# A change to a kernel

A Trainium2 kernel in raw Bass. Each change is traced through the code before it is run; then its result is given, and at the end why.

## The inputs

From the reference program:

~~~python
kernel_name = 'mk_flamingo_gated_d2_seqx_r8_b63ef2'
~~~

The reference program's inputs, by name, type and shape:

~~~text
x: float32 [8, 256, 256]
ctx_2048: float32 [8, 64, 256]
g_xattn: float32 [2]
g_ffn: float32 [2]
L0_xattn_Wq: float32 [256, 256]
L0_xattn_Wg: float32 [256, 256]
L0_xattn_bg: float32 [256]
L0_xattn_Wkv: float32 [512, 256]
L0_xattn_Wo: float32 [256, 256]
L0_ffn_router_w: float32 [8, 256]
L0_ffn_w_gate: float32 [8, 256, 176]
L0_ffn_w_up: float32 [8, 256, 176]
L0_ffn_w_down: float32 [8, 176, 256]
L0_ffn_sw_gate: float32 [256, 704]
L0_ffn_sw_up: float32 [256, 704]
L0_ffn_sw_down: float32 [704, 256]
L0_ffn_shared_gate_w: float32 [256]
L1_xattn_Wq: float32 [256, 256]
L1_xattn_bq: float32 [256]
L1_xattn_Wkv: float32 [256, 512]
L1_xattn_bkv: float32 [512]
L1_xattn_Wp: float32 [256, 256]
L1_xattn_bp: float32 [256]
L1_ffn_router_w: float32 [16, 256]
L1_ffn_gate_w: float32 [16, 176, 256]
L1_ffn_up_w: float32 [16, 176, 256]
L1_ffn_down_w: float32 [16, 256, 176]
L1_ffn_shared_gate_w: float32 [704, 256]
L1_ffn_shared_up_w: float32 [704, 256]
L1_ffn_shared_down_w: float32 [256, 704]
L1_ffn_se_gate_w: float32 [1, 256]
~~~

## The kernel

This version passes the check below. Parts that the changes do not touch are left out, as marked.

~~~python
import math
from contextlib import ExitStack
import concourse.bass as bass
from concourse import mybir
F32 = mybir.dt.float32
F16 = mybir.dt.float16
I16 = mybir.dt.int16
I32 = mybir.dt.int32
U32 = mybir.dt.uint32
ACT = mybir.ActivationFunctionType
ALU = mybir.AluOpType
AX = mybir.AxisListType.X
P = 128
D = 256
C = D // P
# ... lines 16 to 23 left out
class Count:
    def __init__(self, sem, start):
        self.sem, self.start = sem, start
def gated_flamingo(nc, a, out):
    T = a["x"].shape[0]
    NT = T // P
# ... lines 30 to 34 left out
    EG = a["gu0"].shape[2]
    EI = EG // 2
# ... lines 37 to 42 left out
    E = (a["gu0"].shape[0], a["gu1"].shape[0])
    TOPK = (2, 4)
    NG = tuple(((T * TOPK[l] + E[l] * (P - 1)) // P + 1) // 2 for l in range(2))
    NS = tuple(2 * n for n in NG)
    PK = tuple(D + E[l] for l in range(2))
    HW = 16.0
    xw = [nc.dram_tensor(f"token_table_{l}", [T + P, PK[l]], F32, kind="Internal").ap() for l in range(2)]
    ys = [nc.dram_tensor(f"slot_table_{l}", [NS[l] * P, D], F32, kind="Internal").ap() for l in range(2)]
    with ExitStack() as ctx:
        def sb(name, shape, dt=F32):
            return ctx.enter_context(nc.sbuf_tensor("sb_" + name, shape, dt))
        def sem(name):
            return ctx.enter_context(nc.semaphore(name))
        PS = ctx.enter_context(nc.psum_tensor("PS", [P, 8, 512], F32))
        x_sb = sb("x_sb", [P, NT, D])
# ... lines 58 to 69 left out
        wqp = sb("wqp", [P, 2, C, 2 * D], F16)
        wkv = sb("wkv", [P, 2, C, 2 * D], F16)
        rw = [sb(f"rw{l}", [P, 2, C, E[l] + 1], F16) for l in range(2)]
        ctxT = sb("ctxT_hl", [P, 2, C, CTX], F16)
        EXP_COLS = 16 * (2 * C * EG + 2 * 2 * D)
        region = sb("region", [P, EXP_COLS], F16)
        reg32 = region[:, :].bitcast(F32)
        half = EXP_COLS // 2
        GU = (region[:, half:half + 8 * 4 * EG // 1].rearrange("p (e h c n) -> p e h c n", e=8, h=2, c=C),
              region[:, 0:16 * 4 * EG].rearrange("p (e h c n) -> p e h c n", e=16, h=2, c=C))
        DN = (region[:, half + 8 * 4 * EG:EXP_COLS].rearrange("p (e h c n) -> p e h c n", e=8, h=2, c=2),
              region[:, 16 * 4 * EG:EXP_COLS].rearrange("p (e h c n) -> p e h c n", e=16, h=2, c=2))
        sgu = sb("sgu", [P, 2, C, SG], F16)
        sdn = sb("sdn", [P, 2, SFULL + 1, D], F16)
        stg = sb("stg", [P, 4, 2 * EG])
# ... lines 85 to 110 left out
        low32 = reg32[:, 6144:half // 2].rearrange("p (r n) -> p r n", n=512)
# ... lines 112 to 115 left out
        bg = reg32[0:LO_ROW + 1, 5700:5700 + D]
        bg_hi = reg32[0:LO_ROW + 1, 5956:5956 + D // 2].bitcast(F16)
# ... lines 118 to 126 left out
        place = sb("place", [P, 4, NT], U32)
        idf32 = w0_as_f32[:, 2400:2400 + max(NS)]
        bst2 = sb("bst2", [P, 2, 2, 16])
        tga = sb("tga", [P, 2])
# ... lines 131 to 164 left out
        def at_least(eng, s, base, n):
            if isinstance(base, int) and base + n <= 0:
                return
            assert isinstance(base, int) or n > 0, "a wait on a register's value has to be positive"
            if isinstance(s, Count):
                s, n = s.sem, n + s.start
            if isinstance(base, int):
                if base + n > 0:
                    eng.wait_ge(s, base + n)
            else:
                eng.wait_ge(s, base + n)
# ... lines 176 to 178 left out
        brow32 = xnf[0:LO_ROW + 1, 0:3, :]
        brow_hi = xnf[0:LO_ROW + 1, 4:6, :].rearrange("p t d -> p (t d)").bitcast(F16)[:, 0:3 * D].rearrange("p (n d) -> p n d", d=D)
        w0f, w1f, ctxf = reg32[:, 0:2560], reg32[:, 2560:4608], reg32[:, 4608:5632]
        w0v = w0f.rearrange("p (c n) -> p c n", c=C)
        W0_PARTS = (slice(2 * D, 4 * D), slice(0, 2 * D), slice(4 * D, 5 * D))
        w1v = w1f.rearrange("p (c n) -> p c n", c=C)
        rwf = [reg32[:, 5632:5632 + C * 9], reg32[:, 5664:5664 + C * 17]]
        def inside(base, s, lo, hi):
            return not isinstance(base, int) or lo <= base + s < hi
        def bc(ap, n):
            return ap.unsqueeze(len(ap.shape)).broadcast_to(list(ap.shape) + [n])
        kv_ps = sem("kv_ps"); kv_parts = sem("kv_parts"); kv_k = sem("kv_k"); kv_kh = sem("kv_kh")
        kv_kl = sem("kv_kl"); sum_ps = sem("sum_ps"); sum_f = sem("sum_f"); sum_hi = sem("sum_hi")
        nm_ready = sem("nm_ready"); rows_ready = sem("rows_ready")
        a_xn = sem("a_xn"); a_xT = sem("a_xT"); a_xh = sem("a_xh"); a_xl = sem("a_xl"); a_qg = sem("a_qg")
        a_act = sem("a_act"); a_phi = sem("a_phi"); a_phih = sem("a_phih"); a_phil = sem("a_phil")
        a_nd = sem("a_nd"); a_og = sem("a_og"); a_ogT = sem("a_ogT"); a_ogh = sem("a_ogh")
        a_ogl = sem("a_ogl"); a_out = sem("a_out"); a_x = sem("a_x")
        la_e, la_r, la_phi, la_att, la_og = (low32[:, i] for i in range(5))
        la_t = (low32[:, 5], low32[:, 6])
        la_z = sm[:, 0:2, :]
        la_x = [(wkh[:, 2 * u], wkh[:, 2 * u + 1]) for u in range(2)]
        la_ph, la_pl, la_oh, la_ol = (wkh[:, 4 + i] for i in range(4))
        def stats(*tiles):
            nc.vector.drain()
            for n, t in enumerate(tiles):
                nc.vector.bn_stats(bst[:, n, :], x_sb[:, t, :])
            nc.vector.drain()
            for n, t in enumerate(tiles):
                nc.vector.bn_aggr(mv[:, t, :], bst[:, n, :])
        def stats_end(first, end):
# ... lines 210 to 216 stand in the diff
                for n, (i, j) in enumerate(HL):
                    last = nc.tensor.matmul(out_, lhs(i, c), rhs(j, c), start=(c == 0 and n == 0 and not begun),
                                            stop=(c == C - 1 and n == 2 and not more))
            return last
        def bias_rows(out_, rows, skip=False):
            return nc.tensor.matmul(out_, ones_h[:, :], rows, start=False, stop=True, skip_group_check=skip)
        KSH = SFULL + 1
        BLK = T // 512
        NSH = BLK * KSH
        HALF = KSH
        HR = 4
        def both(name, *first):
            s = sem(name)
            return Count(s, 0), Count(s, first[0])
        r_xn = both("r_xn", NT // 2)
        r_xT = both("r_xT", NT // 2)
        r_xh = both("r_xh", NT // 2)
        r_xl = both("r_xl", NT // 2)
        r_lg = both("r_lg", NT // 2)
        r_lgc = both("r_lgc", NT // 2)
        r_xd = both("r_xd", NT // 2)
        r_nm = both("r_nm", 1)
        r_shift = both("r_shift", 1)
        r_exp = both("r_exp", 1)
        r_sel = both("r_sel", 1)
        r_wd = both("r_wd", 1)
        r_count = both("r_count", 1)
        r_past = both("r_past", 1)
        r_texp = both("r_texp", 1)
        r_slots = both("r_slots", 1)
        r_rows = both("r_rows", TOPK[0])
        r_list = both("r_list", 1)
        r_numbers = both("r_numbers", 1)
        r_ids = both("r_ids", 1)
        r_place = both("r_place", 1)
        r_tiles = both("r_tiles", 1)
        stored = both("stored", 16 * (NT // 2))
        wstored = both("wstored", 32)
        s_gu = both("s_gu", NSH)
        s_silu = both("s_silu", NSH)
        s_h = both("s_h", NSH)
        s_hh = both("s_hh", NSH)
        s_hl = both("s_hl", NSH)
        s_d = both("s_d", NSH)
        s_accr = both("s_accr", BLK)
        e_xT = both("e_xT", NG[0])
        e_xh = both("e_xh", NG[0])
        e_xl = both("e_xl", NG[0])
        e_gu = both("e_gu", NG[0])
        e_silu = both("e_silu", NG[0])
        e_h = both("e_h", NG[0])
        e_hT = both("e_hT", NG[0])
        e_hh = both("e_hh", NG[0])
        e_hl = both("e_hl", NG[0])
        e_d = both("e_d", NG[0])
        e_y = both("e_y", NG[0])
        XR = 4
# ... lines 274 to 282 stand in the diff
        onehot_r = xnf_flat.bitcast(F16).rearrange("p (k r t) -> p k r t", k=4, t=NT)
        onehot_c = [w0_as_f32.bitcast(F16)[:, 0:TOPK[l] * NT * NS[l]].rearrange("p (k j t) -> p k j t", k=TOPK[l], t=NT)
                    for l in range(2)]
        numbers = [w.rearrange("p (r t) -> p r t", t=NT) for w in
# ... lines 287 to 299 stand in the diff
        wtmp = [bst2[:, u, :, :] for u in range(2)]
        def token_rows(ap, t, n, cols):
            r = t * P + (P if t >= NT // 2 else 0)
            return ap[r:r + n * P, cols].rearrange("(n p) d -> p n d", p=P)
        CHOICES = 1
        LIST_STEP = tuple(CHOICES + k + 4 for k in TOPK)
        FIRST_STEPS = tuple(max(HALF + 2, n + 1) for n in LIST_STEP)
        def route_pe(pe, l):
            n = E[l] + 1
            for j in range(NT // 2 + 1):
                if j < NT // 2:
                    at_least(pe, r_xn[l], 0, j + 1)
                    at_least(pe, r_xd[l], 0, j + 1)
                    at_least(pe, r_xl[l], 0, j - 1)
                    for c in range(C):
                        for i in range(2):
                            last = nc.tensor.transpose(PS[:, j % 2, c * TB + i * P:c * TB + (i + 1) * P],
                                                       xnf[:, 2 * j + i, c * P:(c + 1) * P], idf[:, :])
                    last.then_inc(r_xT[l].sem, 1)
                if j >= 1:
                    at_least(pe, r_xl[l], 0, j)
                    at_least(pe, r_lgc[l], 0, j - 2)
                    for i in range(2):
                        t = 2 * (j - 1) + i
                        last = mm3(PS[:, 2 + (j - 1) % 2, i * n:(i + 1) * n], lambda i, c: xnT[:, i, c, t * P:(t + 1) * P],
                                   lambda j, c: rw[l][:, j, c, :])
                    last.then_inc(r_lg[l].sem, 1)
        def counts_pe(pe, l):
            at_least(pe, r_sel[l], 0, 1)
            cnt = PS[:, 6, 0:(NT + 1) * E[l]]
            nc.tensor.matmul(cnt, tri[:, :], selm[:, :, 0:E[l]], start=True, stop=False, skip_group_check=True)
            for t in range(NT):
                last = nc.tensor.matmul(PS[:, 6, (t + 1) * E[l]:(NT + 1) * E[l]], ones_h[:, :],
                                        selm[:, t:t + 1, 0:E[l]].broadcast_to([P, NT - t, E[l]]),
                                        start=False, stop=(t == NT - 1), skip_group_check=True)
            last.then_inc(r_count[l].sem, 1)
        def list_pe(pe, l, k):
# ... lines 337 to 340 left out
            if k == TOPK[l] - 1:
# ... lines 342 to 346 left out
        def route_act(act, l):
            act.wait_ge(rstd_ready, 2 + 3 * l)
            at_least(act, r_nm[l], 0, 1)
            for j in range(NT // 2 + 1):
                if j < NT // 2:
                    t = 2 * j
                    nc.scalar.activation(xnf[:, t, :], x_sb[:, t, :], ACT.Identity, bias=nmr[:, t:t + 1],
# ... lines 354 to 358 left out
        def softmax_act(act, l):
            at_least(act, r_shift[l], 0, 1)
            nc.scalar.activation(ex[:, :, 0:E[l]], ex[:, :, 0:E[l]], ACT.Exp)
            nc.scalar.activation(sm[:, 1, :], lg[:, :, E[l]], ACT.Exp, scale=-1.0).then_inc(r_exp[l].sem, 1)
        def route_dve(dve, l):
            n = E[l]
# ... lines 365 to 367 left out
            def normalise(t):
                nc.vector.tensor_scalar(xnf[:, t, :], x_sb[:, t, :], mv[:, t, 0:1], rstd[:, t:t + 1],
# ... lines 370 to 383 left out
        def best_dve(dve, l):
            n, k_ = E[l], TOPK[l]
# ... lines 386 to 403 left out
        def best_slots(dve, l):
            n, k_ = E[l], TOPK[l]
# ... lines 406 to 412 left out
        def weights_dve(dve, l):
            n = E[l]
# ... lines 415 to 433 left out
        def bases_dve(dve, l):
            n = E[l]
# ... lines 436 to 461 left out
        def slots_dve(dve, l):
            k_ = TOPK[l]
# ... lines 464 to 467 left out
            nc.vector.tensor_copy(place[:, 0:k_, :], s_).then_inc(r_place[l].sem, 1)
# ... lines 469 to 488 left out
        def list_dve(dve, l):
            k_, n = TOPK[l], NS[l]
# ... lines 491 to 497 left out
            nc.vector.tensor_tensor(expert_of[l], bc(texpf[:, 0:n], E[l]),
                                    io[:, 0:E[l]].unsqueeze(1).broadcast_to([P, n, E[l]]), ALU.is_equal)
            if l == 1:
                stores_needed(dve)
        def stores_needed(dve):
            for u in range(2):
                nc.vector.tensor_scalar(past_f[:, u, :], sm[0:1, 5, E[1] - TOPK[1]:E[1]], 0.25, -0.625 - 0.5 * u, ALU.mult, ALU.add)
# ... lines 505 to 508 left out
        def route_part_dve(dve, l, s):
            k_ = TOPK[l]
# ... lines 511 to 523 left out
                list_dve(dve, l)
        def route_part_pe(pe, l, s):
            k_ = TOPK[l]
            if s == CHOICES + 1:
                counts_pe(pe, l)
            elif s == CHOICES + 3:
                tiles_pe(pe, l)
            elif CHOICES + 4 <= s < CHOICES + 4 + k_:
                list_pe(pe, l, s - CHOICES - 4)
        def table_dma(sp, l):
            for j in range(NT // 2):
                at_least(sp, r_xn[l], 0, j + 1)
                at_least(sp, r_xd[l], 0, j + 1)
                sp.dma_start(token_rows(xw[l], 2 * j, 2, slice(0, D)), xnf[:, 2 * j:2 * j + 2, :]).then_inc(stored[l].sem, 16)
            at_least(sp, r_wd[l], 0, 1)
            for i in range(2):
                t = i * NT // 2
                sp.dma_start(token_rows(xw[l], t, NT // 2, slice(D, PK[l])), ex[:, t:t + NT // 2, 0:E[l]])\
                    .then_inc(wstored[l].sem, 16)
        def zero_fill(sp, l):
            sp.dma_start(xw[l][T // 2:T // 2 + P, :], zero[:, 0:PK[l]]).then_inc(zeroed[l], 16)
        ZERO_PARTS = 16
        def zero_slots(sp, n):
            tiles = NS[1] // ZERO_PARTS
            sp.dma_start(ys[1][n * tiles * P:(n + 1) * tiles * P, :].rearrange("(n p) d -> n p d", p=P),
                         xw[1][T // 2:T // 2 + P, 0:D].unsqueeze(0).broadcast_to([tiles, P, D])).then_inc(table_zeroed, 16)
        def rows_dma(sp, l):
            for g in range(NG[l]):
                at_least(sp, e_y[l], 0, g + 1)
                sp.dma_start(ys[l][2 * g * P:(2 * g + 2) * P, :].rearrange("(n p) d -> p n d", p=P),
                             yb[g % 2].rearrange("p (n d) -> p n d", n=2)).then_inc(e_st[l][g % 2].sem, 16)
                if l == 0 and g % 3 == 1 and g // 3 < LOOP_ITEMS:
# ... lines 556 to 562 stand in the diff
            def gather(g):
                at_least(pl, e_h[l], 0, g + 1 - XR)
                for n in range(2):
                    nc.gpsimd.indirect_dma_start(xg[l][:, 2 * (g % XR) + n, :], None, xw[l][:, :],
                                                 bass.IndirectOffsetOnAxis(ap=ids[:, 2 * g + n:2 * g + n + 1], axis=0))\
                        .then_inc(e_ld[l][g % XR].sem, 16)
            if l == 0:
                split_items(pl, 0, FIRST_ITEMS)
            at_least(pl, r_ids[l], 0, 1)
            at_least(pl, stored[l], 0, 16 * (NT // 2))
            at_least(pl, wstored[l], 0, 32)
            pl.wait_ge(zeroed[l], 16)
            for g in range(NG[l]):
                gather(g)
                n = g - 2
                if l == 0 and n >= 0 and n // 3 < LOOP_ITEMS:
                    split_part(pl, FIRST_ITEMS + n // 3, n % 3)
        def needed_rows(pl, end):
            at_least(pl, r_place[1], 0, 1)
            pl.wait_ge(past_ready, 1)
            past = [nc.gpsimd.value_load(past_i[0:1, u, end:end + 1], min_val=0, max_val=8 * NG[1] - 16) for u in range(2)]
            for u in range(2):
                at_least(pl, e_st[1][u], past[u], 16)
                nc.gpsimd.tensor_tensor(past_seen[:, u, end:end + 1], mhalf[0:1, 0:1], mhalf[0:1, 0:1], ALU.add)
        def stored_rows(pl, l):
            at_least(pl, r_place[l], 0, 1)
            for u in range(2):
                at_least(pl, e_st[l][u], 0, 16 * len(range(u, NG[l], 2)))
        def gather_rows(pl, t):
            r = t % CR
            at_least(pl, c_used[0], 0, t + 1 - CR)
            for k in range(TOPK[0]):
# ... lines 595 to 640 stand in the diff
            return 2 if l == 1 else 1
        LOW_AT = P // 2
        DOWN_PARTS = ((P, 0, 0, 0), (P, 0, 0, 1), (P, 1, 0, 0), (LOW_AT + EREM, 0, 1, 0), (LOW_AT + EREM, 0, 1, 1))
        def ffn_pe(pe, l):
            def shared_gate_up(s):
                u, k, b = s % 2, s % KSH, s // KSH
                at_least(pe, s_h[l], 0, s - 1)
                for h in range(2 if k < SFULL else 1):
                    last = mm3(PS[:, 2 * u + h, :], lambda i, c: sgu[:, i, c, (2 * k + h) * P:(2 * k + h + 1) * P],
                               lambda j, c: xnT[:, j, c, b * 512:(b + 1) * 512])
                last.then_inc(s_gu[l].sem, 1)
            def shared_down(s):
                k, v = s % KSH, s % HR
                at_least(pe, s_hl[l], 0, s + 1)
                if k == 0:
                    at_least(pe, s_accr[l], 0, s // KSH + 1 - sums_ahead(l))
                first = shared_sums(l, s)
                for i in range(4):
                    for n, (h, j) in enumerate(HL if k < SFULL else HL[:2]):
                        last = nc.tensor.matmul(PS[:, first + i // 2, i % 2 * D:(i % 2 + 1) * D],
                                                wkh[:, HR * h + v, i * P:(i + 1) * P],
                                                sdn[:, j, k, :], start=(k == 0 and n == 0 and i % 2 == 0),
                                                stop=(k == KSH - 1 and n == 1), skip_group_check=True)
                last.then_inc(s_d[l].sem, 1)
            at_least(pe, r_lgc[l], 0, NT // 2)
            pe.wait_ge(shared_ready[l], 1)
            for s in range(FIRST_STEPS[l]):
                route_part_pe(pe, l, s)
                if s < HALF:
                    shared_gate_up(s)
                if 2 <= s < HALF + 2:
                    shared_down(s - 2)
# ... lines 673 to 677 left out
            def transposes(base, s):
                at_least(pe, e_ld[l][s % XR], base * 8, 32 * (s // XR + 1))
                for n in range(2):
                    for c in range(C):
                        last = nc.tensor.transpose(PS[:, 4 + s % 2, (2 * n + c) * P:(2 * n + c + 1) * P],
                                                   xg[l][:, 2 * (s % XR) + n, c * P:(c + 1) * P], idf[:, :])
                last.then_inc(e_xT[l].sem, 1)
            def experts(base, s):
                j = slice(2 * (base + s), 2 * (base + s) + 2) if isinstance(base, int) else bass.ds(base * 2 + 2 * s, 2)
                return nc.values_load_multi_w_load_instructions(
                    texp[0:1, j], [mybir.EngineType.PE], min_val=0, max_val=E[l] - 1,
                    skip_runtime_bounds_check_because="the table's entries are clamped to E - 1 where it is written")[1]
            def group(base, s):
                u = s % 2
                if inside(base, s, 0, NG[l] - 1):
                    transposes(base, s + 1)
                if inside(base, s, 0, NG[l]):
                    e = experts(base, s)
                    at_least(pe, e_xl[l], base, s + 1)
                    for n in range(2):
                        last = mm3(PS[:, 2 * u + n, 0:EG], lambda i, c: wkh[:, 2 * u + i, (2 * n + c) * P:(2 * n + c + 1) * P],
                                   lambda h, c: GU[l][:, bass.ds(e[n], 1), h, c, :].rearrange("p o n -> p (o n)"))
                    last.then_inc(e_gu[l].sem, 1)
                at_least(pe, e_hl[l], base, s - 1)
                if inside(base, s, 1, NG[l] + 1):
# ... lines 703 to 708 left out
                if inside(base, s, 2, NG[l] + 2):
                    e = experts(base, s - 2)
                    at_least(pe, e_y[l], base, s - 2)
                    for n in range(2):
                        for p, (r, i, c, h) in enumerate(DOWN_PARTS):
                            last = nc.tensor.matmul(PS[:, 7, n * D:(n + 1) * D],
                                                    wkh[0:r, 4 + 2 * u + i, (2 * c + n) * P:(2 * c + n + 1) * P],
                                                    DN[l][0:r, bass.ds(e[n], 1), h, c, :].rearrange("p o n -> p (o n)"),
# ... lines 717 to 719 left out
            steps(pe, NG[l] + 2, XR, XR, 3, group)
            pe.drain().then_inc(experts_used, 1)
            at_least(pe, e_h[l], 0, NG[l])
            for s in range(HALF, NSH + 2):
                if s < NSH:
# ... lines 725 to 730 left out
        def ffn_act(act, l):
# ... lines 732 to 753 left out
            def group(base, s):
                u = s % 2
                if inside(base, s, 0, NG[l] - 1):
                    high_x(base, s + 1)
                if inside(base, s, 0, NG[l]):
                    at_least(act, e_gu[l], base, s + 1)
                    at_least(act, e_h[l], base, s - 1)
                    nc.scalar.activation(wk1[:, u, 0:EG].rearrange("p (n i) -> p n i", n=2), PS[:, 2 * u:2 * u + 2, 0:EI],
                                         ACT.Silu, scale=1 / SW).then_inc(e_silu[l].sem, 1)
                if inside(base, s, 1, NG[l] + 1):
                    at_least(act, e_hT[l], base, s)
                    nc.scalar.activation(wkh[:, 6 - 2 * u, 0:2 * P], PS[:, 6, 0:2 * P], ACT.Copy)
                    nc.scalar.activation(wkh[0:EREM, 6 - 2 * u, 2 * P:4 * P], PS[0:EREM, 6, 2 * P:4 * P],
                                         ACT.Copy).then_inc(e_hh[l].sem, 1)
            at_least(act, s_d[l], 0, HALF)
            high_x(0, 0)
            steps(act, NG[l] + 1, 2, 4, 2, group)
            at_least(act, e_d[l], 0, NG[l])
            for s in range(HALF, NSH + 1):
                if s < NSH:
                    shared_silu(s)
                if s >= HALF + 1:
                    shared_high(s - 1)
                if l == 0:
                    ahead_act(act, s - HALF)
        def ffn_dve(dve, l):
            n_ = E[l]
            def shared_out(b):
                at_least(dve, s_d[l], 0, (b + 1) * KSH)
                dve.drain()
                first = shared_sums(l, b * KSH)
                for i in range(4):
                    t = 4 * b + i
                    last = nc.vector.scalar_tensor_tensor(x_sb[:, t, :], PS[:, first + i // 2, i % 2 * D:(i % 2 + 1) * D],
                                                          sgate[:, t:t + 1], x_sb[:, t, :], ALU.mult, ALU.add)
                last.then_inc(s_accr[l].sem, 1)
            def combine(t):
                r = t % CR
                at_least(dve, c_ld[r], 0, 16 * TOPK[0] * (t // CR + 1))
                for k in range(2):
                    dve.drain()
# ... lines 795 to 820 stand in the diff
                dve.drain()
                at_least(dve, s_silu[l], 0, s + 1)
                at_least(dve, s_hh[l], 0, s - 1)
                up = PS[0:r, 2 * u + 1, :] if k < SFULL else PS[SREM:2 * SREM, 2 * u, :]
                nc.vector.scalar_tensor_tensor(wk1[0:r, 2 + u, :], up, 1 / SW, wk1[0:r, u, :],
                                               ALU.mult, ALU.mult).then_inc(s_h[l].sem, 1)
            def shared_low(s):
                u, r = s % 2, (P if s % KSH < SFULL else SREM)
                at_least(dve, s_hh[l], 0, s + 1)
                at_least(dve, s_d[l], 0, s + 1 - HR)
                low = wkh[:, HR + s % HR, :] if r == P else wkh[SREM:2 * SREM, s % HR, :]
                nc.vector.tensor_tensor(low, wk1[0:r, 2 + u, :], wkh[0:r, s % HR, :],
                                        ALU.subtract).then_inc(s_hl[l].sem, 1)
            for s in range(max(HALF + 3, FIRST_STEPS[l])):
                if s == HALF + 2:
                    shared_out(0)
                route_part_dve(dve, l, s)
                if s < HALF:
                    shared_product(s)
                if 1 <= s < HALF + 1:
                    shared_low(s - 1)
            def low_x(base, s):
                at_least(dve, e_xh[l], base, s + 1)
                nc.vector.tensor_tensor(wkh[:, 2 * (s % 2) + 1, :], PS[:, 4 + s % 2, :], wkh[:, 2 * (s % 2), :],
                                        ALU.subtract).then_inc(e_xl[l].sem, 1)
                j = slice(2 * (base + s), 2 * (base + s) + 2) if isinstance(base, int) else bass.ds(base * 2 + 2 * s, 2)
                v, r = s % 2, 2 * (s % XR)
                nc.vector.tensor_tensor(wtmp[v][:, :, 0:n_], xg[l][:, r:r + 2, D:D + n_], expert_of[l][:, j, :], ALU.mult)
                dve.drain()
                nc.vector.tensor_reduce(wv[v], wtmp[v][:, :, 0:n_], AX, ALU.add)
                dve.drain()
            def group(base, s):
                u = s % 2
                if inside(base, s, 0, NG[l] - 1):
                    low_x(base, s + 1)
                if inside(base, s, 0, NG[l]):
                    at_least(dve, e_silu[l], base, s + 1)
                    for n in range(2):
                        last = nc.vector.scalar_tensor_tensor(wk1[:, 2 + u, n * EI:(n + 1) * EI], PS[:, 2 * u + n, EI:EG],
                                                              wv[u][:, n:n + 1], wk1[:, u, n * EI:(n + 1) * EI],
                                                              ALU.mult, ALU.mult)
                    last.then_inc(e_h[l].sem, 1)
                if inside(base, s, 1, NG[l] + 1):
                    at_least(dve, e_hh[l], base, s)
                    nc.vector.tensor_tensor(wkh[:, 7 - 2 * u, 0:2 * P], PS[:, 6, 0:2 * P], wkh[:, 6 - 2 * u, 0:2 * P],
                                            ALU.subtract)
                    nc.vector.tensor_tensor(wkh[LOW_AT:LOW_AT + EREM, 6 - 2 * u, 2 * P:4 * P], PS[0:EREM, 6, 2 * P:4 * P],
                                            wkh[0:EREM, 6 - 2 * u, 2 * P:4 * P], ALU.subtract).then_inc(e_hl[l].sem, 1)
                if inside(base, s, 2, NG[l] + 2):
                    at_least(dve, e_d[l], base, s - 1)
                    at_least(dve, e_st[l][u], base * 8, 16 * ((s - 2) // 2))
                    nc.vector.tensor_copy(yb[u], PS[:, 7, :]).then_inc(e_y[l].sem, 1)
            nc.vector.memset(wkh[LOW_AT - 32:LOW_AT, 4::2, 2 * P:4 * P], 0.0)
            dve.drain()
            low_x(0, 0)
            steps(dve, NG[l] + 2, XR, XR, 3, group)
            for s in range(HALF, NSH + 3):
                i = s - HALF
                if i >= KSH + 2 and (s - 2) % KSH == 0:
                    shared_out((s - 2) // KSH - 1)
                if s < NSH:
                    shared_product(s)
                if l == 0:
                    ahead_dve(dve, i)
                if HALF + 1 <= s < NSH + 1:
# ... lines 886 to 898 stand in the diff
                    if b == 0:
                        stats_end(0, EARLY)
            return combine
        p_v = sem("p_v"); p_vq = sem("p_vq"); p_vT = sem("p_vT"); p_sv = sem("p_sv"); p_wh = sem("p_wh")
        p_k = sem("p_k"); p_kq = sem("p_kq"); p_kT = sem("p_kT"); p_kd = sem("p_kd"); p_kpad = sem("p_kpad"); p_kf = sem("p_kf"); p_ks = sem("p_ks")
        q_xn = sem("q_xn"); q_xT = sem("q_xT"); q_xh = sem("q_xh"); q_xl = sem("q_xl"); q_ps = sem("q_ps")
        q_frac = sem("q_frac"); q_int = sem("q_int"); q_T = sem("q_T"); q_ready = sem("q_ready")
        h_qk = sem("h_qk"); h_max = sem("h_max"); h_exp = sem("h_exp")
        h_pT = [sem(f"h_pT{u}") for u in range(4)]; h_pv = sem("h_pv")
        o_norm = sem("o_norm"); o_T = sem("o_T"); o_hi = sem("o_hi"); o_lo = sem("o_lo"); o_y = sem("o_y"); o_x = sem("o_x")
        PAIRS = HEADS // 2
        NQ = NT * PAIRS
        AHEAD, BEHIND, LB = 2, 4, 5
        STEPS = NQ + 2 * PAIRS
        def wait_transposed(eng, n):
            if n >= 0:
                eng.wait_ge(h_pT[n % 4], 16 * (n // 4 + 1))
        GROUPS = NT // 2
        GSTEPS = 2 * PAIRS
        q_row = q_t = xn32[:, 0:2 * D]
        q_hl = xn32[:, 4 * D:6 * D].bitcast(F16).rearrange("p (h n) -> p h n", h=2)
        small = slotv
        q_ic = xn32[:, 8 * D:16 * D].bitcast(F16).rearrange("p (t n) -> p t n", t=2)[:, :, 0:4 * D]
        q_i = q_ic.rearrange("p t (h i d) -> p t h i d", i=4, d=HD)
        o_n = [xn32[:, u * D:(u + 2) * D] for u in (2, 14)]
        o_hl = xn32[:, 6 * D:8 * D].bitcast(F16).rearrange("p (h n) -> p h n", h=2)
        q_s = small[:, 2:4, :]
        o_sum = [small[:, 6 + u] for u in range(2)]
        h_nb = [small[:, 10 + u, 0:2] for u in range(3)]
        h_any = [wk1[:, u // 2, u % 2 * (CTX // 2):(u % 2 + 1) * (CTX // 2)].bitcast(F16) for u in range(6)]
        q_iT = [w.bitcast(F16).rearrange("p (g n) -> p g n", n=P) for w in
# ... lines 930 to 952 left out
        def values_act_weights(act):
            act.wait_ge(p_sv, 1)
            for c in range(C):
                last = nc.scalar.activation(wqp[:, 0, c, D:2 * D], w1v[:, c, 3 * D:4 * D], ACT.Copy,
# ... lines 957 to 984 left out
        def values_dve_weights(dve):
            dve.wait_ge(p_wh, 1)
            for c in range(C):
                nc.vector.scalar_tensor_tensor(wqp[:, 1, c, D:2 * D], w1v[:, c, 3 * D:4 * D], svw[:, c:c + 1],
                                               wqp[:, 0, c, D:2 * D], ALU.mult, ALU.subtract)
        def keys_pe_products(pe, j):
            if j > 0:
                pe.wait_ge(p_kf, j)
            for t in (2 * j, 2 * j + 1):
                bank = PS[:, 7, t % 2 * D:(t % 2 + 1) * D]
                for c in range(C):
                    for n, (i, h) in enumerate(HL):
# ... lines 997 to 1031 left out
        def keys_apart(dve):
            at_least(dve, p_kd, 0, KT)
            for u in range(2):
                at_least(dve, e_st[0][u], 0, 16 * len(range(u, NG[0], 2)))
# ... lines 1036 to 1042 left out
        def deviations_dve(dve, n, first, end):
            dve.wait_ge(rstd_ready, n)
            nc.vector.scalar_tensor_tensor(nmr[:, first:end], mv[:, first:end, 0], -1.0, rstd[:, first:end],
# ... lines 1046 to 1055 left out
        def query_products(pe, G, j):
            at_least(pe, q_xl, 0, G + 1)
            out_ = q_bank[:, j * D:(j + 1) * D]
            mm3(out_, lambda i, c: q_hl[:, i, (2 * j + c) * P:(2 * j + c + 1) * P],
                lambda i, c: wqp[:, i, c, 0:D], more=True)
# ... lines 1061 to 1098 left out
        def ahead_pe(pe, i):
            if i == 8:
                at_least(pe, e_y[0], 0, NG[0])
# ... lines 1102 to 1133 left out
        def attn1_pe(pe):
# ... lines 1135 to 1162 left out
            def project(o, j):
                at_least(pe, o_lo, 0, o + 1)
                out_ = o_bank[:, j * D:(j + 1) * D]
                mm3(out_, lambda i, c: o_hl[:, i, (2 * j + c) * P:(2 * j + c + 1) * P],
                    lambda i, c: wqp[:, i, c, D:2 * D], more=True)
# ... lines 1168 to 1170 left out
            at_least(pe, s_h[0], 0, NSH)
# ... lines 1172 to 1200 left out
        def attn1_act(act):
            def exponentials(s):
                u, pair, v = s % 3, s % PAIRS, (s // PAIRS) % 2
                wait_transposed(act, s - 4)
                if s == 2:
                    at_least(act, c_used[0], 0, NT)
# ... lines 1207 to 1215 left out
            at_least(act, s_hl[0], 0, NSH)
            at_least(act, s_d[0], 0, NSH)
# ... lines 1218 to 1234 left out
        def attn1_dve(dve, combine):
# ... lines 1236 to 1254 left out
            def update(o):
                at_least(dve, o_y, 0, o + 1)
                xt = x_sb[:, 2 * o:2 * o + 2, :].rearrange("p t d -> p (t d)")
                nc.vector.scalar_tensor_tensor(xt, o_bank, tgw[:, 1:2], xt, ALU.mult, ALU.add).then_inc(o_x, 1)
# ... lines 1259 to 1295 left out
        items = []
        gu1 = [(P, a["gu1"][e].rearrange("(c p) n -> p c n", c=C), GU[1][:, e, 0], GU[1][:, e, 1]) for e in range(E[1])]
        GU_EARLY = half // (4 * EG)
        items += gu1[:GU_EARLY]
        items += [(P, a["dn1"][e].rearrange("(c p) n -> p c n", c=2), DN[1][:, e, 0], DN[1][:, e, 1]) for e in range(E[1])]
        items += gu1[GU_EARLY:]
        EXPERTS_END = len(items)
        g = a["sgu1"].rearrange("(c p) n -> p c n", c=C)
        for n in range(4):
            cols = slice((n % 2) * (SG // 2), (n % 2 + 1) * (SG // 2))
            items.append((P, g[:, n // 2:n // 2 + 1, cols], sgu[:, 0, n // 2:n // 2 + 1, cols], sgu[:, 1, n // 2:n // 2 + 1, cols]))
        g = a["sdn1"][0:SFULL * P, :].rearrange("(c p) n -> p c n", p=P)
        for n in range(0, SFULL, 2):
            cs = slice(n, min(n + 2, SFULL))
            items.append((P, g[:, cs, :], sdn[:, 0, cs, :], sdn[:, 1, cs, :]))
        items.append((P, a["sdn1"][SFULL * P:, :].unsqueeze(1), sdn[:, 0, SFULL:SFULL + 1, :], sdn[:, 1, SFULL:SFULL + 1, :]))
        ROUNDS0 = 2 + E[0] // 2
# ... lines 1313 to 1315 left out
        def staged(n):
            rows, src = items[n][:2]
            _, c_, w_ = src.shape
            return stg[0:rows, n % 4, 0:c_ * w_].rearrange("p (c n) -> p c n", n=w_)
        def load_item(eng, n):
            eng.wait_ge(stg_split[n % 4], ROUNDS0 + n // 4)
            eng.dma_start(staged(n), items[n][1]).then_inc(stg_loaded[n % 4], 16)
        def wait_loaded(eng, n):
            eng.wait_ge(stg_loaded[n % 4], 16 * (ROUNDS0 + n // 4 + 1))
        def split_part(pl, n, part):
            rows, src, hi, lo = items[n]
# ... lines 1327 to 1336 left out
            else:
# ... lines 1338 to 1341 left out
                if n == len(items) - 1:
                    pl.drain().then_inc(shared_ready[1], 1)
        def split_turn(s):
            free = [r for r in range(NQ) if all(query_step(r, j) is None for j in (ROWS, *range(PARTS, PARTS + 4)))]
            turns = 3 * (len(items) - BEFORE_KEYS)
# ... lines 1347 to 1351 left out
        def split_items(pl, first, end):
            for n in range(first, end):
                for part in range(3):
                    split_part(pl, n, part)
        def attn1_sp(sp):
            for s in range(NQ):
                at_least(sp, h_exp, 0, 2 * s + 2)
                at_least(sp, h_pv, 0, s - 3)
                if s == 2:
                    at_least(sp, c_used[0], 0, NT)
                sp.dma_start_transpose(h_T[s % 4].rearrange("p (g n) -> p g n", n=P), h_p[s % 4]).then_inc(h_pT[s % 4], 16)
                n, part = split_turn(s - 1)
                if part == 2 and n + 4 < len(items):
                    load_item(sp, n + 4)
        @block.sync
        def _(sp):
# ... lines 1368 to 1371 left out
            sp.dma_start(x_sb[:, :, :], a["x"].rearrange("(t p) d -> p t d", p=P)).then_inc(ld_x, 16)
            sp.dma_start(g4[:, 0:2], a["g_xattn"].rearrange("(o n) -> o n", o=1).broadcast_to([P, 2])).then_inc(ld_small, 16)
            sp.dma_start(g4[:, 2:4], a["g_ffn"].rearrange("(o n) -> o n", o=1).broadcast_to([P, 2])).then_inc(ld_small, 16)
            for n, name in enumerate(("bq", "bk", "bp")):
# ... lines 1376 to 1386 left out
            def load(slot, rounds, src, cols, rows=P):
                at_least(sp, stg_split[slot], *rounds)
                sp.dma_start(stg[0:rows, slot, 0:cols].rearrange("p (c n) -> p c n", n=src.shape[-1]), src)\
# ... lines 1390 to 1398 left out
            def two_experts(base, s):
                for k in range(2):
                    e = base * 2 + 2 * s + k if isinstance(base, int) else bass.ds(base * 2 + (2 * s + k), 1)
                    ge = a["gu0"][e] if isinstance(base, int) else a["gu0"][e, :, :].rearrange("o h n -> (o h) n")
                    de = a["dn0"][e] if isinstance(base, int) else a["dn0"][e, :, :].rearrange("o h n -> (o h) n")
                    load(2 * k, (base, 2 + s), ge.rearrange("(c p) n -> p c n", c=C), 2 * EG)
                    load(2 * k + 1, (base, 2 + s), de.rearrange("(c p) n -> p c n", c=2), 2 * D)
            sp.wait_ge(zeroed[1], 16)
            for s in range(E[0] // 2):
# ... lines 1408 to 1424 left out
        def split_on_pool(pl, slot, seen, cols, hi, lo, rows=P):
            pl.wait_ge(stg_loaded[slot], seen)
            w = stg[0:rows, slot, 0:cols]
# ... lines 1428 to 1432 left out
        def split_layer0(pl):
# ... lines 1434 to 1445 left out
            split_experts0(pl, KEYS_EXPERT[2], E[0] - 2)
        def split_experts0(pl, first, end):
            for e in range(first, end):
                k, seen = e % 2, 16 * (3 + e // 2)
                split_on_pool(pl, 2 * k, seen, 2 * EG, GU[0][:, e, 0].rearrange("p c n -> p (c n)"),
# ... lines 1451 to 1453 left out
            if end == E[0]:
# ... lines 1455 to 1480 left out
        def queries(pl, G):
# ... lines 1482 to 1484 left out
            for t in (2 * G, 2 * G + 1):
                last = nc.gpsimd.tensor_scalar(q_row[:, t % 2 * D:(t % 2 + 1) * D], x_sb[:, t, :], rstd[:, t:t + 1], nmr[:, t:t + 1],
# ... lines 1487 to 1547 left out
        def _(pl):
# ... lines 1549 to 1596 left out
            def inverse_deviation(n, first=0, end=NT):
                pl.wait_ge(stats_ready, n + 1)
                nc.gpsimd.tensor_tensor(rstd[:, first:end], ve[:, first:end], mhalf[:, first:end],
# ... lines 1600 to 1603 left out
            split_experts0(pl, E[0] - 2, E[0])
# ... lines 1605 to 1611 left out
        def _(act):
# ... lines 1613 to 1617 left out
            def high_w1():
                act.wait_ge(ld_w1, 16)
                nc.scalar.activation(wqp[:, 0, :, 0:D], w1v[:, :, 0:D], ACT.Copy, scale=SW)
# ... lines 1621 to 1645 left out
            def normalise(base, s):
                at_least(act, a_xT, base, s - 1)
                for i in range(2):
                    if isinstance(base, int):
                        t = 2 * (base + s) + i
                        xt, r, m = x_sb[:, t, :], rstd[:, t:t + 1], nmr[:, t:t + 1]
                    else:
                        t = bass.ds(base * 2 + (2 * s + i), 1)
                        xt, r, m = x_sb[:, t, :].rearrange("p o d -> p (o d)"), rstd[:, t], nmr[:, t]
                    last = nc.scalar.activation(xnf[:, 2 * (s % 2) + i, :], xt, ACT.Identity, bias=m, scale=r)
# ... lines 1656 to 1698 left out
        def _(dve):
# ... lines 1700 to 1702 left out
            for n, cols in enumerate(W0_PARTS):
# ... lines 1704 to 1706 left out
            def low_w1():
                dve.wait_ge(hi_done, 5)
                nc.vector.scalar_tensor_tensor(wqp[:, 1, :, 0:D], w1v[:, :, 0:D], SW, wqp[:, 0, :, 0:D],
# ... lines 1710 to 1719 left out
                nc.vector.tensor_scalar(tga[:, :], tgw[:, 2:4], 1 / HW, None, ALU.mult)
# ... lines 1721 to 1763 left out
            def batch(s):
# ... lines 1765 to 1773 left out
                if s >= 4:
                    at_least(dve, a_out, 0, s - 3)
                    t = 2 * (s - 4)
                    xt = x_sb[:, t:t + 2, :].rearrange("p t d -> p (t d)")
                    nc.vector.scalar_tensor_tensor(xt, PS[:, 6, :], tg[:, 0:1], xt, ALU.mult, ALU.add).then_inc(a_x, 1)
# ... lines 1779 to 1816 left out
        def _(pe):
# ... lines 1818 to 1824 left out
            for t in range(KT):
# ... lines 1826 to 1835 left out
                for b in (2 * t, 2 * t + 1):
                    r = slice(SB_ * (b % 2), SB_ * (b % 2 + 1))
                    for m in range(C):
# ... lines 1839 to 1841 left out
                        for n, (i, j) in enumerate(HL):
# ... lines 1843 to 1856 left out
            def summary(base, s, i, m, k):
                b = base + s if isinstance(base, int) else bass.ds(base + s, 1)
# ... lines 1859 to 1862 left out
            def batch(s):
# ... lines 1864 to 1877 left out
                if 1 <= s < NB + 1:
                    at_least(pe, a_phil, 0, s)
                    at_least(pe, a_og, 0, s - 1)
                    for k in range(2):
                        for i in range(2):
                            for m in range(C):
                                n_ = P // HD if k else P
                                o_ = PS[:, 3 + k, (i * C + m) * n_:(i * C + m + 1) * n_]
                                for n, (h, j) in enumerate(HL):
# ... lines 1887 to 1922 left out
def laid_out(inputs):
    import numpy as np
    v = {k: np.asarray(a) for k, a in inputs.items()}
# ... lines 1926 to 1940 left out
    for l, (g, u, d) in enumerate(((v["L0_ffn_sw_gate"], v["L0_ffn_sw_up"], v["L0_ffn_sw_down"]),
# ... lines 1942 to 1951 left out
def kernel(**inputs):
# ... lines 1953 to 1957 left out
    aps = {k: nc.dram_tensor(k, v.shape, _mybir.dt.from_np(v.dtype), kind="ExternalInput").ap()
           for k, v in arrays.items()}
# ... lines 1960 to 1964 left out
~~~

## The check

Each version is built for the chip and then run in the instruction-level simulator with its race detector on. The run must end, and the outputs must be finite and agree with the reference within bounds. A version can fail by a data race, a semaphore race, a deadlock, NaN or inf, wrong values, a read of memory that it has not written, or a refusal by the build. The simulator fills memory that was never written with NaN and refuses most reads of bytes that still belong to an earlier tile.

## Change 1, to the kernel above

~~~diff
--- before.py
+++ after.py
@@ -210,7 +210,7 @@
             nc.vector.drain()
             nc.vector.tensor_scalar(ve[:, first:end], mv[:, first:end, 1], LN_EPS, None, ALU.add).then_inc(stats_ready, 1)
         EARLY = LATE = 4
-        LOW_STEP, HIGH_STEP = 8, 16
+        PAIRS_LEAD, LAST_PAIRS = 2, 16
         STATS_STEPS = (4, 8, 14)
         def mm3(out_, lhs, rhs, more=False, begun=False):
             for c in range(C):
@@ -274,9 +274,9 @@
         CR = 4
         e_ld = list(zip(*(both(f"e_ld{u}", 32 * len(range(u, NG[0], XR))) for u in range(XR))))
         e_st = list(zip(*(both(f"e_st{u}", 16 * len(range(u, NG[0], 2))) for u in range(2))))
-        c_ld, sum_ld = (list(w) for w in zip(*(both(f"c_ld{r}", 16 * TOPK[0] * NT // CR) for r in range(CR))))
-        sum_ld += [Count(sem(f"sum_ld{r}"), 0) for r in range(CR, NT // 2)]
-        high_ld = [Count(s.sem, s.start + 32 * len(range(u, NG[1], XR))) for u, s in enumerate(e_ld[1])]
+        c_ld, pair_ld = (list(w) for w in zip(*(both(f"c_ld{r}", 16 * TOPK[0] * NT // CR) for r in range(CR))))
+        pair_ld += [Count(sem(f"pair_ld{m}"), 0) for m in range(CR, 3 * CR)]
+        PAIR_SEMS = len(pair_ld)
         c_used = both("c_used", NT)
         xnf_flat = xnf[:, :, :].rearrange("p t d -> p (t d)")
         xg = [xnf_flat[:, 0:2 * XR * PK[l]].rearrange("p (r d) -> p r d", d=PK[l]) for l in range(2)]
@@ -287,13 +287,10 @@
                    (region[:, half - 5120:half - 5120 + P * NT], ctxT[:, :, :, :].rearrange("p h c n -> p (h c n)"))]
         yb = [w0_as_f32[:, 512 * u:512 * (u + 1)] for u in range(2)]
         expert_of = [w0_as_f32[:, 1024:1024 + NS[l] * E[l]].rearrange("p (j e) -> p j e", e=E[l]) for l in range(2)]
-        stg_flat = stg[:, :, :].rearrange("p s n -> p (s n)")
-        wqp32 = wqp[:, :, :, :].rearrange("p h c n -> p (h c n)").bitcast(F32)
         yr = [xnf_flat[:, r * 2 * D:(r + 1) * 2 * D].rearrange("p (k d) -> p k d", d=D) for r in range(CR)]
-        y_sum = [w[:, n * D:(n + 1) * D] for w, tiles in ((stg_flat, 8), (wqp32, 4), (xnf_flat[:, 12 * D:16 * D], 4))
-                 for n in range(tiles)]
-        y_high = [reg32[:, t * D:(t + 1) * D] for t in range(NT)]
-        y_last = [reg32[:, (NT + t) * D:(NT + t + 1) * D] for t in range(NT)]
+        GU_PLACES = E[1] * 4 * EG // 2 // D
+        first_place = [*range(0, 2 * NT, 2), *range(GU_PLACES, GU_PLACES + 2 * NT - 2, 2), 2 * NT]
+        y_pair = [reg32[:, n * D:(n + 2) * D].rearrange("p (t d) -> p t d", d=D) for n in first_place]
         past_ready = sem("past_ready")
         table_zeroed = sem("table_zeroed")
         wv = [sm[:, 12 + u, 0:2] for u in range(2)]
@@ -556,7 +553,7 @@
                     load_item(sp, FIRST_ITEMS + 4 + g // 3)
         def out_dma(sp):
             for t in range(NT):
-                at_least(sp, c_used[1], 0, t + 1)
+                at_least(sp, c_used[1], 0, t // 2 + 1)
                 at_least(sp, s_accr[1], 0, t // 4 + 1)
                 sp.dma_start(out.rearrange("(t p) d -> t p d", p=P)[t], x_sb[:, t, :]).then_inc(out_done, 16)
         def ffn_pool(pl, l):
@@ -595,46 +592,18 @@
                 nc.gpsimd.indirect_dma_start(yr[r][:, k, :], None, ys[0][:, :],
                                              bass.IndirectOffsetOnAxis(ap=place[:, k, t:t + 1], axis=0))\
                     .then_inc(c_ld[r].sem, 16)
-        def gather_tile(pl, place_, k, t, done, add=False):
-            nc.gpsimd.indirect_dma_start(place_[t], None, ys[1][:, :],
-                                         bass.IndirectOffsetOnAxis(ap=place[:, k, t:t + 1], axis=0),
-                                         compute_op=ALU.add if add else ALU.bypass).then_inc(done.sem, 16)
-        ROWS_AHEAD = 6
-        OWN_LAST = range(NT - ROWS_AHEAD, NT)
-        def write_low(pl, t):
-            gather_tile(pl, y_sum, 3, t, sum_ld[t // 2])
-        def add_low(pl, t):
-            if t % 2 == 0:
-                at_least(pl, sum_ld[t // 2], 0, 32)
-            gather_tile(pl, y_sum, 2, t, sum_ld[t // 2], add=True)
-        def write_high(pl, t):
-            gather_tile(pl, y_high, 1, t, high_ld[t // 4])
-        def add_high(pl, t):
-            if t % 4 == 0:
-                at_least(pl, high_ld[t // 4], 0, 64)
-            gather_tile(pl, y_high, 0, t, high_ld[t // 4], add=True)
-        def write_last(pl, t):
-            if t % 2 == 0:
-                at_least(pl, sum_ld[t // 2], 0, 64)
-            gather_tile(pl, y_last, 0, t, sum_ld[t // 2])
+        def pair_of(k, t):
+            return (TOPK[1] - 1 - k) * NT // 2 + t // 2
         def combine_rows(pl):
-            needed_rows(pl, 0)
-            for t in range(ROWS_AHEAD):
-                write_low(pl, t)
-            needed_rows(pl, 1)
-            for t in range(ROWS_AHEAD, NT):
-                add_low(pl, t - ROWS_AHEAD)
-                write_low(pl, t)
-            needed_rows(pl, 2)
-            for t in range(ROWS_AHEAD):
-                add_low(pl, NT - ROWS_AHEAD + t)
-                write_high(pl, t)
-            needed_rows(pl, 3)
-            for t in range(ROWS_AHEAD, NT):
-                add_high(pl, t - ROWS_AHEAD)
-                write_high(pl, t)
-            for t in OWN_LAST:
-                write_last(pl, t)
+            for k in range(TOPK[1] - 1, -1, -1):
+                needed_rows(pl, TOPK[1] - 1 - k)
+                for t in range(NT):
+                    m = pair_of(k, t)
+                    if t % 2 == 0:
+                        at_least(pl, pair_ld[m % PAIR_SEMS], 0, 32 * (m // PAIR_SEMS))
+                    nc.gpsimd.indirect_dma_start(y_pair[m][:, t % 2, :], None, ys[1][:, :],
+                                                 bass.IndirectOffsetOnAxis(ap=place[:, k, t:t + 1], axis=0))\
+                        .then_inc(pair_ld[m % PAIR_SEMS].sem, 16)
         def shared_sums(l, s):
             return 6 if l == 1 and s // KSH % 2 else 4
         def sums_ahead(l):
@@ -795,26 +764,19 @@
                     last = nc.vector.scalar_tensor_tensor(x_sb[:, t, :], yr[r][:, k, :], tga[:, 0:1],
                                                           x_sb[:, t, :], ALU.mult, ALU.add)
                 last.then_inc(c_used[0].sem, 1)
-            def add_rows(t, y):
-                return nc.vector.scalar_tensor_tensor(x_sb[:, t, :], y[t], tga[:, 1:2], x_sb[:, t, :], ALU.mult, ALU.add)
-            def combine_low(*tiles):
+            def combine_pair(m):
+                k, t = TOPK[1] - 1 - m // (NT // 2), 2 * (m % (NT // 2))
+                at_least(dve, pair_ld[m % PAIR_SEMS], 0, 32 * (m // PAIR_SEMS + 1))
+                xt = x_sb[:, t:t + 2, :]
+                last = nc.vector.scalar_tensor_tensor(xt, y_pair[m], tga[:, 1:2], xt, ALU.mult, ALU.add)
+                if k == 0:
+                    last.then_inc(c_used[1].sem, 1)
+            def combine_pairs(i):
+                def through(i):
+                    return TOPK[1] * NT // 2 if i >= LAST_PAIRS else max(0, PAIRS_LEAD + 3 * i // 2)
                 dve.drain()
-                for t in tiles:
-                    at_least(dve, sum_ld[t // 2], 0, 64)
-                    add_rows(t, y_sum)
-            def combine_high(*tiles):
-                dve.drain()
-                for t in tiles:
-                    of_four = range(t // 4 * 4, t // 4 * 4 + 4)
-                    at_least(dve, high_ld[t // 4], 0, 16 * (4 + sum(1 for i in of_four if i not in OWN_LAST)))
-                    last = add_rows(t, y_high)
-                    if t not in OWN_LAST:
-                        last.then_inc(c_used[1].sem, 1)
-            def combine_last(*tiles):
-                dve.drain()
-                for t in tiles:
-                    at_least(dve, sum_ld[t // 2], 0, 96)
-                    add_rows(t, y_last).then_inc(c_used[1].sem, 1)
+                for m in range(through(i - 1), through(i)):
+                    combine_pair(m)
             def shared_product(s):
                 u, k = s % 2, s % KSH
                 r = P if k < SFULL else SREM
@@ -886,13 +848,8 @@
                     shared_low(s - 1)
                 if l == 0 and 1 <= i < 1 + NT - LATE:
                     combine(i - 1)
-                if l == 1 and 0 <= i - LOW_STEP < NT // 2:
-                    combine_low(2 * (i - LOW_STEP), 2 * (i - LOW_STEP) + 1)
-                if l == 1 and i >= HIGH_STEP and s < NSH + 2:
-                    combine_high(2 * (i - HIGH_STEP), 2 * (i - HIGH_STEP) + 1)
-                if l == 1 and s == NSH + 2:
-                    combine_high(*range(2 * (i - HIGH_STEP), NT))
-                    combine_last(*OWN_LAST)
+                if l == 1 and i <= LAST_PAIRS:
+                    combine_pairs(i)
                 if l == 0 and i in STATS_STEPS:
                     b = STATS_STEPS.index(i)
                     stats(*range(4 * b, 4 * b + 4))
~~~

### Trace

1. Hunks in order.
   - Constants: `LOW_STEP, HIGH_STEP` become `PAIRS_LEAD, LAST_PAIRS = 2, 16`.
   - Semaphores: `sum_ld` and `high_ld` give way to `pair_ld` (four `c_ld` semaphores with a start, plus eight new ones).
   - Buffers: `y_sum`, `y_high` and `y_last` give way to `y_pair` inside `region`.
   - `out_dma`: the `c_used[1]` threshold becomes `t // 2 + 1`.
   - `combine_rows`: 64 plain gathers, with no accumulating DMA.
   - DVE: `combine_pair` and `combine_pairs` replace four functions, and their call moves to i = 0..16.

2. Sizes. The old `y_sum` had 8+4+4 tiles, so NT = 16. The views give E[1] = 16 and TOPK[1] = 4. `low32[:, 6]` needs seven rows of 512 above column 6144, so `half // 2` is at least 9728 and EG at least 352. At EG = 352, `reg32` has 19456 columns, which is 76 places of 256. `GU_PLACES` = 16·4·352/2/256 = 44. At EG = 384 it would be 48 of 80 places; the shape of the argument is the same.

3. Places. `range(0, 32, 2)` gives 16 entries, `range(44, 74, 2)` gives 15, and the last is 32. That makes 32 = 4·16/2 pairs. They cover places 0–31, 44–73 and 32–33. No place repeats and the highest end is 74 of 76. Bounds and pair-against-pair overlap are closed.

4. Can a gather overwrite weights that the PE still reads? A GU[1] expert takes 704 fp32 columns and a DN[1] expert takes 512 (two places).
   - k=3, m 0..7: columns 0–4095, GU experts 0–5.
   - k=2, m 8..15: columns 4096–8191, GU experts 5–11.
   - k=1, m 16..23: places 44–59, DN experts 0–7.
   - k=0, m 24..30: places 60–73, DN experts 8–14. m 31: columns 8192–8703, GU experts 11–12.

5. What holds those writes back? `needed_rows(pl, end)` reads `past_i`, built from `sm[0:1, 5, E[1] - TOPK[1]:E[1]]`, and waits on both parities of `e_st[1]`. The lines filling `sm` row 5 are left out. The printed slice and its use by slot position fit tile ends of experts 12, 13, 14 and 15. The chain for a stored group is PE `e_d`, DVE `e_y`, SP store, `e_st`, Pool. So the first call covers all groups through expert 12, and the writes touch only GU 0–5. The later calls cover more. DN 8–14 is written after `needed_rows(pl, 3)`.

6. Trailing groups are the dangerous case: they run to `NG[1]`, with table entries "clamped to E - 1". They read GU expert 15 (columns 10560–11263) and DN expert 15 (places 74–75). The places skip 34–43 and stop at 73, so neither is touched. The odd last entry `2 * NT` is what keeps m = 31 off DN 15.

7. Other users of `region` in this interval: `low32`, `bg`, `w0f` and `numbers[0]` belong to earlier phases, and `numbers[1]` is in `ctxT`. The Pool's weight splits finish with `pl.drain().then_inc(shared_ready[1], 1)`, on which the PE waits before layer 1's experts. The old `y_high` and `y_last` wrote this region too, but later; the earlier start is covered by step 5.

8. Does each k find its rows stored? The old code gathered k=3 after call 0, k=2 after call 1, k=1 after call 2 and k=0 after call 3. The new loop calls `needed_rows(pl, TOPK[1] - 1 - k)`: 0, 1, 2, 3 for k = 3, 2, 1, 0. The pairing is identical.

9. Semaphore arithmetic. `PAIR_SEMS` = 4 + 8 = 12. `c_ld` starts at 16·2·16/4 = 128, matching layer 0's four tiles × two gathers × 16 per slot. For m=0, Pool has no wait and adds 32; DVE waits for 128+32. For m=12, Pool first waits for 160, then adds 32, and DVE waits for 192. For m=24, Pool waits 192 and DVE 224. m=31 uses semaphore 7: Pool waits 64, DVE 96.
   The Trainium skill's DMA page warns that two DMAs in flight on one semaphore make intermediate counts meaningless. Here each wait is for the sum of both gathers of a pair, and no next pair starts on that semaphore before the full count. A slow DVE wait for the first round is already satisfied by the first pair alone.

10. Could layer 1's increments on `c_ld` meet a layer 0 wait? Pool reaches them after `r_place[1]`, which DVE raises after its layer 0 combines. Ordered. The eight new semaphores net four more than before; the printed names total about 125, with more left out.

11. DVE schedule. `through(-1)` = max(0, 2 + (-3)//2) = 0. `through(0)` = 2, `through(1)` = 3, `through(2)` = 5, `through(15)` = 24, `through(16)` = 32. Trips cover 0–1, 2, 3–4, …, 24–31 without gap or repeat. The loop ends at i = 3·KSH+2. The old `combine_high(*range(2 * (i - HIGH_STEP), NT))` ran at that i and would have taken negative indices below 16, so i = 16 is reached.

12. Same-engine read after write on `x_sb`. The Vector page says the pipeline flush does not make this safe. Each batch begins with `dve.drain()`. Pairs on the same tiles are eight apart; the largest batch, 24–31, names eight distinct tile pairs. `shared_out` drains before its own updates. Every crossing between the two functions has a drain.

13. Operands: `xt` and `y_pair[m]` are both [P, 2, 256] F32 in SBUF from partition 0, with `tga[:, 1:2]` as a [P,1] scalar. Legal. Each gather destination is [P, 256] F32 from an F32 table. All bytes read by `combine_pair` are filled by both t%2 gathers.

14. `out_dma`: k=0 pairs add one each to `c_used[1]`, in tile order, with start 16. Tile 0 waits 17, tile 15 waits 24. The k=0 add is the last expert addition on that tile, and `s_accr[1]` covers the shared one, whichever comes later.

15. Is the earlier wait at i=0 a hang? DVE waits for pairs 0 and 1, which need `e_st[1]`. Those stores need `e_y`, all raised inside `steps` before this loop. Pool then waits only for its own gathers and those stores, never for later DVE work. At i=16 all stores are likewise already enabled. No cycle appears.

16. The removed Pool waits in `add_low` and `add_high` guarded the accumulates; those writes, and the ones to `stg`, `wqp` and `xnf`, are gone too. Summation order changes only rounding. The riskiest access is the early write of m 0..15 over GU weights during the last experts, closed by `at_least(pl, e_st[1][u], past[u], 16)` and by the skipped expert 15 places. The residual risk lies in the left-out lines building `past_i`. The forecast is a pass.

Verdict before the run: it passes the check (chance of passing: 84 in 100).

### Result

The version passed the check. It also gave the right result on a Trainium2 chip.

## Why change 1 passed

A near version failed with a semaphore race:

~~~text
SemaphoreRace: Pool (I-2058) increments semaphore 199:e_ld1 from 480 to 496 and is not ordered after PE (I-13699)'s wait for it >= 480, which can be met by Pool (I-1980) (incremented it to 464), Pool (I-1983) (incremented it to 480) and also by Pool (I-1983) (incremented it to 480) and this update: on hardware the wait may pass after either.
~~~

From that version to this one:

~~~diff
--- before.py
+++ after.py
@@ -276,6 +276,5 @@
         e_st = list(zip(*(both(f"e_st{u}", 16 * len(range(u, NG[0], 2))) for u in range(2))))
         c_ld, pair_ld = (list(w) for w in zip(*(both(f"c_ld{r}", 16 * TOPK[0] * NT // CR) for r in range(CR))))
-        pair_ld += [Count(s.sem, s.start + 32 * len(range(u, NG[1], XR))) for u, s in enumerate(e_ld[1])]
-        pair_ld += [Count(sem(f"pair_ld{m}"), 0) for m in range(2 * CR, 4 * CR)]
+        pair_ld += [Count(sem(f"pair_ld{m}"), 0) for m in range(CR, 3 * CR)]
         PAIR_SEMS = len(pair_ld)
         c_used = both("c_used", NT)
@@ -291,6 +290,6 @@
         yr = [xnf_flat[:, r * 2 * D:(r + 1) * 2 * D].rearrange("p (k d) -> p k d", d=D) for r in range(CR)]
         GU_PLACES = E[1] * 4 * EG // 2 // D
-        choice_at = {3: 0, 2: NT, 1: GU_PLACES, 0: GU_PLACES + NT}
-        y_rows = {k: reg32[:, first * D:(first + NT) * D].rearrange("p (t d) -> p t d", d=D) for k, first in choice_at.items()}
+        first_place = [*range(0, 2 * NT, 2), *range(GU_PLACES, GU_PLACES + 2 * NT - 2, 2), 2 * NT]
+        y_pair = [reg32[:, n * D:(n + 2) * D].rearrange("p (t d) -> p t d", d=D) for n in first_place]
         past_ready = sem("past_ready")
         table_zeroed = sem("table_zeroed")
@@ -603,5 +602,5 @@
                     if t % 2 == 0:
                         at_least(pl, pair_ld[m % PAIR_SEMS], 0, 32 * (m // PAIR_SEMS))
-                    nc.gpsimd.indirect_dma_start(y_rows[k][:, t, :], None, ys[1][:, :],
+                    nc.gpsimd.indirect_dma_start(y_pair[m][:, t % 2, :], None, ys[1][:, :],
                                                  bass.IndirectOffsetOnAxis(ap=place[:, k, t:t + 1], axis=0))\
                         .then_inc(pair_ld[m % PAIR_SEMS].sem, 16)
@@ -770,5 +769,5 @@
                 at_least(dve, pair_ld[m % PAIR_SEMS], 0, 32 * (m // PAIR_SEMS + 1))
                 xt = x_sb[:, t:t + 2, :]
-                last = nc.vector.scalar_tensor_tensor(xt, y_rows[k][:, t:t + 2, :], tga[:, 1:2], xt, ALU.mult, ALU.add)
+                last = nc.vector.scalar_tensor_tensor(xt, y_pair[m], tga[:, 1:2], xt, ALU.mult, ALU.add)
                 if k == 0:
                     last.then_inc(c_used[1].sem, 1)
~~~

The easiest place to break was the reuse of semaphores for pair gathers. `at_least` returns at once when `base + n <= 0`, so Pool waits for nothing before the first pair on each semaphore. `needed_rows(pl, 0)` waits only for as many stores as `past` names, so PE may still be waiting in `transposes` for later groups' rows.

The near version took `pair_ld` entries 4 to 7 from `e_ld[1]`. Its m = 5 therefore raised `e_ld1` from 480 to 496 while PE's wait for 480 could be open. The message states the rule: such a wait could be met by I-1983 plus this update, without I-1980, the gather counted to 464. The DMA page agrees that increments of DMAs in flight together do not tell which bytes landed.

Here `Count(sem(f"pair_ld{m}"), 0) for m in range(CR, 3 * CR)` gives m = 4 to 11 fresh semaphores with no older waiter. The four `c_ld` ones have older waiters only in layer 0's `combine`, which DVE finishes before raising `r_place[1]`, on which Pool waits. From m = 12 on, Pool waits for the full earlier count, for example 128 + 32 = 160, before it adds more.

The parent kernel also put `high_ld` on `e_ld[1]`, but first raised it after `needed_rows(pl, 2)`. By then Pool had also waited in `add_low` for full counts of its own later gathers, which is the likely protection; the lines building `past_i` are left out.

The trace in hindsight. The forecast was right. Steps 9 and 10 decided it: full counts before each reuse, layer 0's `c_ld` waits ordered by `r_place[1]`, and eight semaphores of their own. Step 5 inferred from left-out lines which expert ends `past_i` holds, and step 16 said so. The pass supports early gathers over the weights for the tested routing; the chip run gave the right result too. Other routings were not run.

To carry over. When a new stream of DMAs takes over a semaphore and starts earlier than before, check that its first increment is ordered, for every older wait on it, after that wait or after the increments that the wait counted. A helper that skips a wait for zero gives no such order.
